# Image network with group norm, motif and selective state-space scan layers

A Trainium2 kernel in raw Bass, and a series of changes to it. Each change is traced through the code, then its result is given.

The scan layers process four images in tiles of 128 partitions by 1024 positions, three tiles to a group and two states to a group. For each group PE spreads the B rows into a PSUM buffer (`spread_b`) and the C rows half by half into a one-bank buffer (`spread_c`). For each tile ACT computes the decay with Exp, DVE multiplies `du2` by the B rows (`inject_tile`) and scans, the state is multiplied by the C rows, on the Pool engine in `cross_scan_layer`, and PE sums the result into `y_ps`. Counting semaphores such as `injected`, `b_ready`, `scanned` and `multiplied` order the engines, and some of their waits carry fixed offsets such as `INJECT0`. In `cross_scan_layer` the one-bank `side_ps` also serves the projections that prepare the next turn and finish the previous image, in an order numbered by `BankUses`.

## The inputs

The reference program's inputs, by name, type and shape:

~~~text
x: float32 [4, 32, 32, 96]
L0_conv_in_proj_weight: float32 [384, 96]
L0_conv_out_proj_weight: float32 [96, 192]
L0_conv_x_proj_weight: float32 [4, 44, 192]
L0_conv_dt_projs_weight: float32 [4, 192, 12]
L0_conv_dt_projs_bias: float32 [4, 192]
L0_conv_A_logs: float32 [768, 16]
L0_conv_Ds: float32 [768]
L0_conv_out_norm_weight: float32 [192]
L0_conv_out_norm_bias: float32 [192]
L2_conv_in_proj_w: float32 [384, 96]
L2_conv_in_proj_b: float32 [384]
L2_conv_conv_w: float32 [192, 1, 3, 3]
L2_conv_conv_b: float32 [192]
L2_conv_x_proj_w: float32 [38, 192]
L2_conv_dt_proj_w: float32 [192, 6]
L2_conv_dt_proj_b: float32 [192]
L2_conv_A_log: float32 [192, 16]
L2_conv_Ds: float32 [192]
L2_conv_ln_g: float32 [192]
L2_conv_ln_b: float32 [192]
L2_conv_out_proj_w: float32 [96, 192]
L2_conv_out_proj_b: float32 [96]
L3_conv_in_proj_weight: float32 [384, 96]
L3_conv_out_proj_weight: float32 [96, 192]
L3_conv_x_proj_weight: float32 [4, 44, 192]
L3_conv_dt_projs_weight: float32 [4, 192, 12]
L3_conv_dt_projs_bias: float32 [4, 192]
L3_conv_A_logs: float32 [768, 16]
L3_conv_Ds: float32 [768]
L3_conv_out_norm_weight: float32 [192]
L3_conv_out_norm_bias: float32 [192]
~~~

## The kernel

This version passes the check below. Parts that the changes do not touch are left out, as marked.

~~~python
from contextlib import ExitStack, contextmanager
import concourse.bass as bass
from concourse import mybir
F32 = mybir.dt.float32
BF16 = mybir.dt.bfloat16
ALU = mybir.AluOpType
ACT = mybir.ActivationFunctionType
B, H, W, C = 4, 32, 32, 96
L = H * W
DI = 192
NS = 16
HALF = 512
BLK = 64
NBLK = DI // BLK
NP = NS // 2
RING = 3
ROUND = 12582912.0
GN_EPS = 1e-5
def halves():
    return [(i, slice(i * HALF, (i + 1) * HALF)) for i in range(L // HALF)]
@contextmanager
def cleared(nc):
# ... lines 23 to 27 left out
def group_norm(nc, name, x_cm, g_cm, group_mean):
    with cleared(nc) as (ctx, sems):
        def sb(n, shape):
            return ctx.enter_context(nc.sbuf_tensor(f"{name}_{n}", shape, F32))
        def sem(n):
            sems.append(nc.alloc_semaphore(name=f"{name}_{n}"))
            return sems[-1]
# ... lines 35 to 43 left out
        ps = ctx.enter_context(nc.psum_tensor(f"{name}_ps", [C, 2, HALF], F32))
# ... lines 45 to 88 left out
def motif_layer(nc, x_cm, g_cm, ident, cols):
    with cleared(nc) as (ctx, sems):
        def sb(n, shape=(128, W, C)):
            return ctx.enter_context(nc.sbuf_tensor(f"motif_{n}", list(shape), F32))
        def sem(n):
            sems.append(nc.alloc_semaphore(name=f"motif_{n}"))
            return sems[-1]
        f, below, base, own, right, diag, cross, acc, val, rnd = (
            sb(n) for n in ("f", "below", "base", "own", "right", "diag", "cross", "acc", "val", "rnd"))
        ps = ctx.enter_context(nc.psum_tensor("motif_ps", [128, 8, HALF], F32))
# ... lines 99 to 134 left out
        R, S = H - 2, C - 2
# ... lines 136 to 175 left out
    def __init__(self, keys):
        self.index = {k: i for i, (k, _) in enumerate(keys)}
        self.buf = dict(keys)
        self.nth, count = {}, [0, 0]
        for k, b in keys:
            self.nth[k] = count[b]
            count[b] += 1
        self.count, self.total = count, len(keys)
def scan_layer(nc, name, x_cm, g_cm, ident, cols_e, hbm, orders, dirs, rank, eps):
    assert orders == dirs == 1
    NJ = -(-dirs * NBLK // 2)
    NT = dirs * NP * NBLK
    RANKS = dirs * rank
    INJECT0 = NBLK + 1
    rows_of = [min(128, dirs * DI - 128 * j) for j in range(NJ)]
    with cleared(nc) as (ctx, sems):
        def sb(n, shape, dt=F32):
            return ctx.enter_context(nc.sbuf_tensor(f"{name}_{n}", shape, dt))
        def sem(n):
            sems.append(nc.alloc_semaphore(name=f"{name}_{n}"))
            return sems[-1]
# ... lines 197 to 243 left out
        y_b = sb("y_b", [BLK, L])
        y_ps = ctx.enter_context(nc.psum_tensor(f"{name}_y_ps", [128, 3, HALF], F32))
        work0 = ctx.enter_context(nc.psum_tensor(f"{name}_work0", [128, L], F32))
        work1 = ctx.enter_context(nc.psum_tensor(f"{name}_work1", [128, L], F32))
        c_ps = ctx.enter_context(nc.psum_tensor(f"{name}_c_ps", [128, HALF], F32))
        work = [work0, work1]
        y_flat = y_ps[:, 0:2, :].rearrange("p a n -> p (a n)")
        (weights, set_up, consts, conved_s, u_ready, ranks_ready, bc_hi, bc_rest, bc_mid,
         bc_ready, sp_abs, sp_exp, sp_one, sp_log, sp_step, decay_ready, scanned, injected, b_ready, c_ready, c_copied,
         multiplied, y_added, y_free, y_out, y_summed, centred, squared, logged, rooted, scaled, affine, gated,
         silued, x_added) = (
            sem(s) for s in (
                "weights", "set_up", "consts", "conved", "u_ready", "ranks_ready",
# ... lines 257 to 268 left out
        def wait_work(eng, b, key):
            eng.wait_ge(work_ready, b * uses.total + uses.index[key] + 1)
        def free_work(ins, key):
            ins.then_inc(work_free[uses.buf[key]], 1)
        def turn(b, o):
            return b * orders + o
# ... lines 275 to 278 left out
        def _(sp):
            for t, key in loads:
                sp.dma_start(t[tuple(slice(None) for _ in t.shape)], hbm[key]).then_inc(weights, 16)
            with sp.Fori(0, B) as b:
                for o in range(orders):
                    it = turn(b, o)
                    sp.wait_ge(y_added, it * NT + RING)
                    for q in range(dirs * NBLK):
                        j, half = q // 2, q % 2
                        rows = slice(half * BLK, half * BLK + BLK)
                        sp.wait_ge(sp_step, (it * NJ + j) * 4 + 4)
                        for side in range(2):
                            to = slice(side * BLK, side * BLK + BLK)
                            sp.dma_start(delta2[to, q, :], delta[rows, j, :]).then_inc(delta2_in[q // NBLK], 16)
                            sp.dma_start(du2[to, q, :], du[rows, j, :]).then_inc(du2_in[q // NBLK], 16)
        @block.tensor
        def _(pe):
            pe.wait_ge(weights, 16 * len(loads))
            pe.wait_ge(set_up, n_setup)
            with pe.Fori(0, B) as b:
# ... lines 299 to 302 left out
                def product(key, rows, parts):
                    dst = claim(key)
                    for i, s in halves():
                        for n, (lhs, rhs) in enumerate(parts):
                            m = nc.tensor.matmul(dst[0:rows, s], lhs, rhs(i, s), start=(n == 0),
                                                 stop=(n == len(parts) - 1))
                    m.then_inc(work_ready, 1)
# ... lines 310 to 315 left out
                for o in range(orders):
# ... lines 317 to 339 left out
                    for i, s in halves():
                        nc.tensor.matmul(y_ps[i * BLK:(i + 1) * BLK, 2, :], skip_diag[0:BLK, o, 1, 0:BLK],
                                         u[0:BLK, 1, s], start=True, stop=False, skip_group_check=True)
                    def spread_b(g, d, p):
                        G = it * dirs * NP + g
                        pe.wait_ge(bc_ready, it * dirs + d + 1)
                        pe.wait_ge(injected, (G - 1) * NBLK + INJECT0)
                        for i, s in halves():
                            m = nc.tensor.matmul(work[g % 2][:, s], pick[:, 2 * p:2 * p + 2, :], bc[:, d, s],
                                                 start=True, stop=True)
                        m.then_inc(b_ready, 1)
                    def spread_c(g, d, p):
                        G = it * dirs * NP + g
                        for i, s in halves():
                            pe.wait_ge(c_copied, G * 2 + i + 1)
                            nc.tensor.matmul(c_ps[:, :], pick[:, NS + 2 * p:NS + 2 * p + 2, :], bc[:, d, s],
                                             start=True, stop=True).then_inc(c_ready, 1)
                    def sum_states(t, c):
                        pe.wait_ge(multiplied, it * NT + t + 1 + RING + 1)
                        for i, s in halves():
                            src = read[:, t % RING, s]
                            if c < 2:
                                lhs = fold[:, BLK * (1 - c):BLK * (1 - c) + 128]
                                m = nc.tensor.matmul(y_ps[:, i, :], lhs, src, start=False, stop=(t == NT - 2))
                            else:
                                m = nc.tensor.matmul(y_ps[i * BLK:(i + 1) * BLK, 2, :], fold[:, BLK:2 * BLK], src,
                                                     start=False, stop=(t == NT - 1), skip_group_check=True)
                        m.then_inc(y_added, 1)
                    for k in range(2):
                        last = [key for key in uses.buf if uses.buf[key] == k and key[1] == o and
                                key[0] in ("u", "ranks", "bc", "dt")][-1]
                        pe.wait_ge(work_free[k], b * uses.count[k] + uses.nth[last] + 2)
                    spread_b(0, 0, 0)
                    spread_b(1, 0, 1)
                    spread_c(0, 0, 0)
                    for t, (d, p, c) in enumerate(tiles):
                        g = t // NBLK
                        if c == 0:
                            if g + 2 < dirs * NP:
                                spread_b(g + 2, (g + 2) // NP, (g + 2) % NP)
                            if g + 1 < dirs * NP:
                                spread_c(g + 1, (g + 1) // NP, (g + 1) % NP)
                        sum_states(t, c)
                pe.wait_ge(y_summed, b + 1)
                product(("mean", 0, 0), 128, [(mean_w[:, :], lambda i, s: y_a[:, s]),
                                              (mean_w[0:BLK, :], lambda i, s: y_b[:, s])])
                pe.wait_ge(squared, b * 2 + 2)
                product(("var", 0, 0), 128, [(mean_w[:, :], lambda i, s: sp_e[:, s]),
# ... lines 388 to 393 left out
        def _(act):
            act.preload_act_table_set("natural_log_exp_and_others")
            act.wait_ge(weights, 16 * len(loads))
            nc.scalar.activation(a_neg[:, :, :, :], a_neg[:, :, :, :], ACT.Exp).then_inc(consts, 1)
            act.wait_ge(consts, 1)
            nc.scalar.mul(a_neg[:, :, :, :], a_neg[:, :, :, :], -1.0).then_inc(consts, 1)
            act.wait_ge(consts, 2)
            act.wait_ge(set_up, n_setup)
            with act.Fori(0, B) as b:
                for o in range(orders):
# ... lines 404 to 429 left out
                    wait_work(act, b, key)
                    nc.scalar.copy(ranks[:, :], work[uses.buf[key]][0:RANKS, :]).then_inc(ranks_ready, 1)
                    act.wait_ge(ranks_ready, it + 1)
                    act.sem_inc(work_free[uses.buf[key]], 1)
# ... lines 434 to 456 left out
                    def copy_c(g):
                        G = it * dirs * NP + g
# ... lines 459 to 506 left out
        def _(dve):
# ... lines 508 to 512 left out
            def setup(ins):
                n[0] += 1
                ins.then_inc(set_up, 1)
# ... lines 516 to 538 left out
            with dve.Fori(0, B) as b:
                for o in range(orders):
# ... lines 541 to 566 left out
                    for j in range(NJ):
# ... lines 568 to 578 left out
                        nc.vector.tensor_tensor(du[0:r, j, :], dl, u[0:r, j, :], ALU.mult).then_inc(sp_step, 1)
                    def inject_tile(t):
                        T, (d, p, c) = it * NT + t, tiles[t]
                        if p == 0 and c == 0:
                            dve.wait_ge(du2_in[d], (it + 1) * 16 * 2 * NBLK)
                        if c == 0:
                            dve.wait_ge(b_ready, it * dirs * NP + t // NBLK + 1)
                        dve.wait_ge(scanned, T - 1 + RING)
                        nc.vector.tensor_tensor(inject[:, t % 2, :], du2[:, d * NBLK + c, :], work[p % 2][:, :],
                                                ALU.mult).then_inc(injected, 1)
                    inject_tile(0)
                    for t, (d, p, c) in enumerate(tiles):
                        T = it * NT + t
                        if t + 1 < NT:
                            inject_tile(t + 1)
                        dve.wait_ge(injected, T + 1 + INJECT0)
                        dve.wait_ge(decay_ready, T + 1)
                        dve.wait_ge(multiplied, T + 2)
                        way = slice(None, None, 1 if d == 0 else -1)
                        nc.vector.tensor_tensor_scan(state[:, t % RING, way], decay[:, t % 2, way],
                                                     inject[:, t % 2, way], 0.0, ALU.mult, ALU.add).then_inc(scanned, 1)
                dve.wait_ge(y_out, 3 * orders * (b + 1))
                dve.sem_inc(y_summed, 1)
                key = ("mean", 0, 0)
                wait_work(dve, b, key)
                nc.vector.tensor_tensor(y_a[:, :], y_a[:, :], work[uses.buf[key]][:, :], ALU.subtract).then_inc(centred, 1)
                nc.vector.tensor_tensor(y_b[:, :], y_b[:, :], work[uses.buf[key]][0:BLK, :],
                                        ALU.subtract).then_inc(centred, 1)
# ... lines 607 to 619 left out
                nc.vector.scalar_tensor_tensor(out=xs, in0=work[uses.buf[key]][0:C, :], scalar=out_bias[:, 0:1],
                                               in1=xs, op0=ALU.add, op1=ALU.add).then_inc(x_added, 1)
                dve.wait_ge(x_added, b + 1)
                dve.sem_inc(work_free[uses.buf[key]], 1)
TURN_TILES = 2 * NP * NBLK
GROUPS = 2 * NP
DECAYS, STATES, READS = 2, 2, 3
LAG = 3
FINISH = {("z", 0): (1, 2), ("mean", 0): (4, 5), ("z", 1): (7, 8), ("var", 0): (10, 11), ("out", 0): (28, 29)}
PREPARE = [{("u", 0): (13, 14), ("u", 1): (16, 17), ("u", 2): (19, 20), ("bc", 0): (22, 23), ("bc", 1): (25, 26),
            ("dt", 0): (31, 32), ("dt", 1): (34, 35), ("dt", 2): (37, 38)},
           {("u", 0): (4, 5), ("u", 1): (7, 8), ("bc", 0): (10, 11), ("bc", 1): (16, 17), ("dt", 0): (19, 20),
            ("u", 2): (22, 23), ("dt", 1): (28, 29), ("dt", 2): (37, 38)}]
ACT_FINISH = {("square", 0): 10, ("square", 1): 11, ("silu", 0): 12, ("rstd", 0): 15, ("affine", 0): 18,
              ("affine", 1): 19}
ACT_PREPARE = [{("hi", 0): 27, ("mid", 0): 28, ("hi", 1): 30, ("mid", 1): 33, ("exp", 0): 36, ("one", 0): 36,
# ... lines 636 to 640 left out
DVE_FINISH = {("join", 0): 3, ("join", 1): 4, ("centre", 0): 8, ("centre", 1): 9, ("scale", 0): 16, ("scale", 1): 17,
              ("gate", 0): 20, ("gate", 1): 20, ("residual", 0): 34}
DVE_PREPARE = [{("rest", 0): 27, ("lo", 0): 29, ("rest", 1): 30, ("lo", 1): 33, ("fix", 0): 38, ("part", 0): 38,
# ... lines 644 to 648 left out
POOL_PREPARE = [{("delta", 0): 38, ("delta", 1): 41, ("delta", 2): 45},
                {("delta", 0): 36, ("delta", 1): 39, ("delta", 2): 45}]
FINISH_STEPS = {"square", "silu", "rstd", "affine", "join", "centre", "scale", "gate", "residual"}
def steps_at(t, turn, prepare, finish={}):
    table = {**(finish if turn.finish else {}), **prepare[turn.r]}
    return [key for key, at in table.items() if at == t]
def side_uses(r, finish):
    table = {**(FINISH if finish else {}), **PREPARE[r]}
    return sorted((t, key, i) for key, ts in table.items() for i, t in enumerate(ts))
class BankUses:
    def __init__(self):
        self.head = {(key, i): n for n, (_, key, i) in enumerate(side_uses(0, False))}
        self.n_head = len(self.head) + 2
        self.body = {}
        for first in (True, False):
            n, table = 0, {}
            for r in range(2):
                sides = side_uses(r, r == 0 and not first)
                for t in range(TURN_TILES):
                    if t % NBLK == 0:
                        for i in range(2):
                            table[r, "C", t // NBLK + 1, i] = n
                            n += 1
                    for at, key, i in sides:
                        if at == t:
                            table[r, key, i] = n
                            n += 1
            self.body[first] = (table, n)
    def base(self, b, first):
        if first:
            return self.n_head
        return b * self.body[False][1] + (self.n_head + self.body[True][1] - self.body[False][1])
def cross_scan_layer(nc, name, x_cm, g_cm, ident, cols_e, hbm, rank, eps):
    DIRS, NT, RANKS = 2, TURN_TILES, 32 + rank
    NJ = DIRS * NBLK // 2
    bank = BankUses()
    with cleared(nc) as (ctx, sems):
        def sb(n, shape, dt=F32):
            return ctx.enter_context(nc.sbuf_tensor(f"{name}_{n}", shape, dt))
        def sem(n):
            sems.append(nc.alloc_semaphore(name=f"{name}_{n}"))
            return sems[-1]
# ... lines 691 to 711 left out
        t_e, t_l, t_r, t_w = (sb(n, [128, L]) for n in ("t_e", "t_l", "t_r", "t_w"))
        delta = sb("delta", [128, NJ, L])
        du_01 = sb("du_01", [128, NJ - 1, L])
        du = [du_01[:, 0, :], du_01[:, 1, :], u[:, NJ - 1, :]]
        delta2 = sb("delta2", [128, DIRS * NBLK, L])
        du2 = sb("du2", [128, DIRS * NBLK, L])
        decay = sb("decay", [128, DECAYS, L])
        state = sb("state", [128, STATES, L])
        inject = sb("inject", [128, 2, L])
        read = sb("read", [128, READS, L])
        c_rows = sb("c_rows", [128, 2, L])
        y_a = sb("y_a", [128, L])
        y_b_ranks = sb("y_b_ranks", [BLK + RANKS, L])
        y_b, ranks = y_b_ranks[0:BLK, :], y_b_ranks[BLK:BLK + RANKS, :]
        e_of = [t_e, t_r, t_e]
        raw_of = [t_w, t_l]
        y_ps = ctx.enter_context(nc.psum_tensor(f"{name}_y_ps", [128, 3, HALF], F32))
        b_ps = [ctx.enter_context(nc.psum_tensor(f"{name}_b_ps{k}", [128, L], F32)) for k in range(2)]
        side_ps = ctx.enter_context(nc.psum_tensor(f"{name}_side_ps", [128, HALF], F32))
        y_flat = y_ps[:, 0:2, :].rearrange("p a n -> p (a n)")
        (weights, set_up, consts, ranked, side_ready, side_free, bc_hi, bc_rest, bc_mid, bc_ready, sp_abs, sp_exp, sp_one,
         sp_log, sp_part, sp_delta, sp_du, decay_ready, scanned, injected, b_ready, multiplied, y_added, y_free, y_out,
         joined, centred, squared, logged, rooted, scaled, affine, silued, gated, x_added) = (
            sem(s) for s in (
                "weights", "set_up", "consts", "ranked", "side_ready", "side_free", "bc_hi", "bc_rest", "bc_mid", "bc_ready",
                "sp_abs", "sp_exp", "sp_one", "sp_log", "sp_part", "sp_delta", "sp_du", "decay_ready", "scanned", "injected",
                "b_ready", "multiplied", "y_added", "y_free", "y_out", "joined", "centred", "squared", "logged",
                "rooted", "scaled", "affine", "silued", "gated", "x_added"))
        delta2_in = [sem(f"delta2_in{d}") for d in range(DIRS)]
        du2_in = [sem(f"du2_in{d}") for d in range(DIRS)]
        PER_DIR = 16 * 2 * NBLK
        MULT0, SCAN0, SUM0, INJECT0 = STATES + 2, DECAYS, READS, NBLK + 1
        class Turn:
            def __init__(self, b, r, first):
                self.b, self.r, self.first = b, r, first
                self.number = b * 2 + r
                self.finish = r == 0 and not first
                self.table, self.base = bank.body[first][0], bank.base(b, first)
                self.next = self.number + 1
                self.next_image = b if r == 0 else ((b + 1) % B)
                self.next_order = 1 - r
                self.done_image = b - 1 if self.finish else None
            def use(self, *key):
                return self.table[(self.r, *key)] + self.base
        class Head:
            next, next_image, next_order, done_image, finish = 0, 0, 0, None, False
            def use(self, key, i):
                return bank.head[key, i]
        class Tail:
            done_image, finish = B - 1, True
            base = bank.base(B, False)
            def use(self, key, i):
                order = [(k, h) for _, k, h in side_uses(0, True) if k in FINISH]
                return self.base + order.index((key, i))
        def over_turns(eng, turn):
            for r in range(2):
                turn(Turn(0, r, True))
            with eng.Fori(1, B) as b:
                for r in range(2):
                    turn(Turn(b, r, False))
        def wait_side(eng, n):
            eng.wait_ge(side_free, n + 2)
# ... lines 774 to 777 left out
        def _(sp):
            for t, key in loads:
                sp.dma_start(t[tuple(slice(None) for _ in t.shape)], hbm[key]).then_inc(weights, 16)
            def copy_blocks(n, q):
# ... lines 782 to 785 left out
                for side in range(2):
                    to = slice(side * BLK, side * BLK + BLK)
                    sp.dma_start(delta2[to, q, :], delta[rows, j, :]).then_inc(delta2_in[q // NBLK], 16)
                    sp.dma_start(du2[to, q, :], du[j][rows, :]).then_inc(du2_in[q // NBLK], 16)
            def copies(n, running):
                if running:
                    sp.wait_ge(y_added, n * NT - NT // 2 + SUM0)
                for q in range(NBLK):
                    copy_blocks(n, q)
                sp.wait_ge(y_added, n * NT + SUM0)
                for q in range(NBLK, 2 * NBLK):
                    copy_blocks(n, q)
# ... lines 798 to 803 left out
        def _(pe):
            pe.wait_ge(weights, 16 * len(loads))
            pe.wait_ge(set_up, n_setup)
            def g_half(image, order, i):
                img = g_cm[:, bass.ts(image, L)]
                if order == 0:
                    return img[:, i * HALF:(i + 1) * HALF]
                return img.rearrange("p (h w) -> p w h", w=W)[:, i * (W // 2):(i + 1) * (W // 2), :]
            def side(turn, key, i):
                kind, j = key
                n, s = turn.use(key, i), slice(i * HALF, (i + 1) * HALF)
                if kind == "u":
                    o = turn.next_order
                    rows, parts = 128, [(w_u[:, j * 128:(j + 1) * 128], g_half(turn.next_image, o, i))]
                elif kind == "bc":
                    k = turn.next_order * 2 + j
                    wait_side(pe, turn.use(("u", 1), 1))
                    rows, parts = 128, [(w_bc_a[:, k, :], u[:, 0, s]), (w_bc_b[:, k, :], u[0:BLK, 1, s])]
                elif kind == "dt":
                    pe.wait_ge(ranked, turn.next * 4 + 4)
                    rows, parts = 128, [(w_dt[:, turn.next_order, j * 128:(j + 1) * 128], ranks[:, s])]
                elif kind == "z":
                    rows, parts = 128, [(w_z[:, j * 128:(j + 1) * 128], g_half(turn.done_image, 0, i))]
                elif kind == "mean":
                    pe.wait_ge(joined, 2 * turn.done_image + 2)
                    rows, parts = 128, [(mean_w[:, :], y_a[:, s]), (mean_w[0:BLK, :], y_b[:, s])]
                elif kind == "var":
                    pe.wait_ge(squared, 2 * turn.done_image + 2)
                    rows, parts = 128, [(mean_w[:, :], t_e[:, s]), (mean_w[0:BLK, :], t_r[0:BLK, s])]
                else:
                    pe.wait_ge(gated, 2 * turn.done_image + 2)
                    rows, parts = C, [(w_o_a[:, :], y_a[:, s]), (w_o_b[:, :], y_b[:, s])]
                pe.wait_ge(side_free, n + 1)
                for k, (lhs, rhs) in enumerate(parts):
                    m = nc.tensor.matmul(side_ps[0:rows, :], lhs, rhs, start=(k == 0), stop=(k == len(parts) - 1))
                m.then_inc(side_ready, 1)
            def spread_b(number, order, g):
                d, p = g // NP, g % NP
                pe.wait_ge(bc_ready, number * 2 + d + 1)
                pe.wait_ge(injected, (number * GROUPS + g - 1) * NBLK + INJECT0)
                for i, s in halves():
                    m = nc.tensor.matmul(b_ps[g % 2][:, s], pick[:, 2 * p:2 * p + 2, :], bc[:, order, d, s],
                                         start=True, stop=True)
                m.then_inc(b_ready, 1)
            def spread_c(number, order, g, use):
                d, p = g // NP, g % NP
                pe.wait_ge(bc_ready, number * 2 + d + 1)
                for i, s in halves():
                    pe.wait_ge(side_free, use + i + 1)
                    nc.tensor.matmul(side_ps[:, :], pick[:, NS + 2 * p:NS + 2 * p + 2, :], bc[:, order, d, s],
                                     start=True, stop=True).then_inc(side_ready, 1)
            def turn_of(turn):
                o, number = turn.r, turn.number
                sides = side_uses(turn.r, turn.finish)
                for t, (d, p, c) in enumerate(tiles):
                    if c == 0:
                        def ahead(n):
                            g = t // NBLK + n
                            return (number, o, g) if g < GROUPS else (turn.next, turn.next_order, g - GROUPS)
                        spread_b(*ahead(2))
                        spread_c(*ahead(1), turn.use("C", t // NBLK + 1, 0))
                    for at, key, i in sides:
                        if at == t:
                            side(turn, key, i)
                    if t == 0:
                        pe.wait_ge(y_free, number + 1)
                    pe.wait_ge(multiplied, number * NT + t + 1 + MULT0)
                    for i, s in halves():
                        src = read[:, t % READS, s]
                        if c < 2:
                            lhs = fold[:, BLK * (1 - c):BLK * (1 - c) + 128]
                            m = nc.tensor.matmul(y_ps[:, i, :], lhs, src, start=(t == 0), stop=(t == NT - 2))
                        else:
                            m = nc.tensor.matmul(y_ps[i * BLK:(i + 1) * BLK, 2, :], fold[:, BLK:2 * BLK], src,
                                                 start=(t == 2), stop=(t == NT - 1), skip_group_check=True)
                    m.then_inc(y_added, 1)
                    if t == 3:
                        for i, s in halves():
                            nc.tensor.matmul(y_ps[:, i, :], skip_diag[:, o, 0, :], u[:, 0, s], start=False, stop=False)
                    if t == 6:
                        for i, s in halves():
                            nc.tensor.matmul(y_ps[i * BLK:(i + 1) * BLK, 2, :], skip_diag[0:BLK, o, 1, 0:BLK],
                                             u[0:BLK, 1, s], start=False, stop=False, skip_group_check=True)
            for _, key, i in side_uses(0, False):
                side(Head(), key, i)
            spread_b(0, 0, 0)
            spread_b(0, 0, 1)
            spread_c(0, 0, 0, bank.n_head - 2)
            over_turns(pe, turn_of)
            for _, key, i in side_uses(0, True):
                if key in FINISH:
                    side(Tail(), key, i)
        @block.scalar
        def _(act):
            act.preload_act_table_set("natural_log_exp_and_others")
            act.wait_ge(weights, 16 * len(loads))
            nc.scalar.activation(a_neg[:, :, :, :], a_neg[:, :, :, :], ACT.Exp).then_inc(consts, 1)
            act.wait_ge(consts, 1)
            nc.scalar.mul(a_neg[:, :, :, :], a_neg[:, :, :, :], -1.0).then_inc(consts, 1)
            act.wait_ge(consts, 2)
            act.wait_ge(set_up, n_setup)
            def take(turn, key, i):
# ... lines 906 to 908 left out
                if kind == "u":
                    if j == 2 and not isinstance(turn, Head):
                        act.wait_ge(du2_in[1], turn.next * PER_DIR)
                    ins = nc.scalar.copy(u[:, j, s], side_ps[:, :])
                elif kind == "bc":
# ... lines 914 to 917 left out
                elif kind == "dt":
                    bias = dt_bias[:, turn.next_order, j:j + 1]
                    if not isinstance(turn, Head):
                        for d in range(DIRS):
                            act.wait_ge(delta2_in[d], turn.next * PER_DIR)
                        act.wait_ge(sp_delta, turn.next * NJ)
                        act.wait_ge(sp_du, turn.next * NJ)
                    if j == 1 and turn.finish:
                        act.wait_ge(x_added, turn.done_image + 1)
                    if j == 2:
                        act.wait_ge(sp_delta, turn.next * NJ + 1)
                    nc.scalar.activation(e_of[j][:, s], side_ps[:, :], ACT.Abs, bias=bias).then_inc(sp_abs, 1)
                    ins = nc.scalar.activation(delta[:, j, s], side_ps[:, :], ACT.Relu, bias=bias)
# ... lines 931 to 938 left out
                else:
                    if not isinstance(turn, Tail):
                        act.wait_ge(sp_delta, turn.next * NJ)
                    ins = nc.scalar.copy(t_r[0:C, s], side_ps[0:C, :])
                ins.then_inc(side_free, 1)
            def step(turn, kind, j):
                if kind in FINISH_STEPS:
                    done = turn.done_image
                if kind == "square":
                    act.wait_ge(centred, 2 * done + 2)
                    if j == 0:
                        nc.scalar.activation(t_e[:, :], y_a[:, :], ACT.Square).then_inc(squared, 1)
                    else:
                        nc.scalar.activation(t_r[0:BLK, :], y_b[:, :], ACT.Square).then_inc(squared, 1)
                elif kind == "silu":
                    wait_side(act, turn.use(("z", 1), 1))
                    nc.scalar.activation(t_w[:, :], t_w[:, :], ACT.Silu).then_inc(silued, 1)
                    nc.scalar.activation(t_l[0:BLK, :], t_l[0:BLK, :], ACT.Silu).then_inc(silued, 1)
                    act.preload_act_table_set("natural_log_exp_and_others")
                elif kind == "rstd":
                    wait_side(act, turn.use(("var", 0), 1))
                    nc.scalar.activation(t_e[:, :], t_e[:, :], ACT.Exp, scale=-0.5).then_inc(rooted, 1)
                elif kind == "affine":
                    act.wait_ge(scaled, 2 * done + 2)
                    y, r = ((y_a, 128), (y_b, BLK))[j]
                    nc.scalar.activation(y[:, :], y[:, :], ACT.Identity, bias=norm_w[0:r, 1, j:j + 1],
                                         scale=norm_w[0:r, 0, j:j + 1]).then_inc(affine, 1)
                elif kind == "hi":
                    wait_side(act, turn.use(("bc", j), 1))
                    nc.scalar.copy(bc[:, turn.next_order, j, :], raw_of[j][:, :]).then_inc(bc_hi, 1)
                elif kind == "mid":
                    act.wait_ge(bc_rest, turn.next * 2 + j + 1)
                    nc.scalar.copy(bc[BLK:128, turn.next_order, j, :], raw_of[j][BLK:128, :]).then_inc(bc_mid, 1)
                elif kind == "exp":
                    act.wait_ge(sp_abs, (turn.next * NJ + j) * 2 + 2)
                    nc.scalar.activation(e_of[j][:, :], e_of[j][:, :], ACT.Exp, scale=-1.0).then_inc(sp_exp, 1)
                elif kind == "one":
                    n = turn.next * NJ + j
                    act.wait_ge(sp_exp, n + 1)
                    act.wait_ge(bc_ready, turn.next * 2 + 2)
                    if j > 0:
                        act.wait_ge(sp_part, n * 2)
                    nc.scalar.activation(t_w[:, :], e_of[j][:, :], ACT.Identity, bias=1.0).then_inc(sp_one, 1)
                else:
                    act.wait_ge(sp_one, turn.next * NJ + j + 1)
                    nc.scalar.activation(t_l[:, :], t_w[:, :], ACT.Ln).then_inc(sp_log, 1)
            def take_y(number, order):
                act.wait_ge(y_added, (number + 1) * NT + SUM0)
                to_a, to_b = (y_a, y_b) if order == 0 else (t_e, t_l)
                if order == 1:
# ... lines 989 to 994 left out
                act.sem_inc(y_free, 1)
            def copy_c(G, slot, use):
                act.wait_ge(multiplied, (G - 1) * NBLK + MULT0)
                for i, s in halves():
                    act.wait_ge(side_ready, use + i + 1)
                    nc.scalar.copy(c_rows[:, slot, s], side_ps[:, :]).then_inc(side_free, 1)
            def turn_of(turn):
                o, number = turn.r, turn.number
                sides = side_uses(turn.r, turn.finish)
                for t, (d, p, c) in enumerate(tiles):
                    if p == 0 and c == 0:
                        act.wait_ge(delta2_in[d], (number + 1) * PER_DIR)
                    act.wait_ge(scanned, number * NT + t - DECAYS + 1 + SCAN0)
                    nc.scalar.activation(decay[:, t % DECAYS, :], delta2[:, d * NBLK + c, :], ACT.Exp,
                                         scale=a_neg[:, o * 2 + d, c, p:p + 1]).then_inc(decay_ready, 1)
                    for at, key, i in sides:
                        if at == t - LAG:
                            take(turn, key, i)
                    if c == 0:
                        g = t // NBLK
                        if g > 0:
                            use = turn.use("C", g, 0)
                        else:
                            use = turn.base - 2 if o == 0 else bank.body[turn.first][0][0, "C", GROUPS, 0] + turn.base
                        copy_c(number * GROUPS + g, g % 2, use)
                    if t == 2 and not (turn.first and o == 0):
                        take_y(number - 1, 1 - o)
                    for kind, j in steps_at(t, turn, ACT_PREPARE, ACT_FINISH):
                        step(turn, kind, j)
# ... lines 1024 to 1048 left out
        def _(pool):
            def step(turn, kind, j):
                pool.wait_ge(sp_part, (turn.next * NJ + j) * 2 + 2)
                nc.gpsimd.tensor_tensor(delta[:, j, :], delta[:, j, :], e_of[j][:, :], ALU.subtract).then_inc(sp_delta, 1)
            def turn_of(turn):
                number = turn.number
                for t in range(NT):
                    g = t // NBLK
                    pool.wait_ge(scanned, number * NT + t + 1 + SCAN0)
                    if t % NBLK == 0:
                        if g > 0:
                            use = turn.use("C", g, 1)
                        else:
                            use = turn.base - 1 if turn.r == 0 else (
                                bank.body[turn.first][0][0, "C", GROUPS, 1] + turn.base)
                        wait_side(pool, use)
                    pool.wait_ge(y_added, number * NT + t - READS + 1 + SUM0)
                    nc.gpsimd.tensor_tensor(read[:, t % READS, :], state[:, t % STATES, :], c_rows[:, g % 2, :],
                                            ALU.mult).then_inc(multiplied, 1)
                    for kind, j in steps_at(t, turn, POOL_PREPARE):
                        step(turn, kind, j)
# ... lines 1070 to 1073 left out
        def _(dve):
# ... lines 1075 to 1079 left out
            def setup(ins):
                n[0] += 1
                ins.then_inc(set_up, 1)
# ... lines 1083 to 1100 left out
            def step(turn, kind, j):
                if kind in FINISH_STEPS:
                    done = turn.done_image
                    y, t_of, r = ((y_a, (t_e, t_r, t_w), 128), (y_b, (t_l, t_r, t_l), BLK))[j]
                if kind == "join":
                    dve.wait_ge(y_out, 6 * done + 6)
                    dst = y[:, :].rearrange("p (h w) -> p w h", w=W)
                    nc.vector.tensor_tensor(dst, dst, t_of[0][0:r, :].rearrange("p (w h) -> p w h", h=H),
                                            ALU.add).then_inc(joined, 1)
                elif kind == "centre":
                    wait_side(dve, turn.use(("mean", 0), 1))
                    nc.vector.tensor_tensor(y[:, :], y[:, :], t_r[0:r, :], ALU.subtract).then_inc(centred, 1)
                elif kind == "scale":
                    dve.wait_ge(rooted, done + 1)
                    nc.vector.tensor_tensor(y[:, :], y[:, :], t_e[0:r, :], ALU.mult).then_inc(scaled, 1)
                elif kind == "gate":
                    dve.wait_ge(affine, 2 * done + 2)
                    dve.wait_ge(silued, 2 * done + 2)
                    nc.vector.tensor_tensor(y[:, :], y[:, :], t_of[2][0:r, :], ALU.mult).then_inc(gated, 1)
                elif kind == "residual":
                    wait_side(dve, turn.use(("out", 0), 1))
                    xs = x_cm[:, bass.ts(done, L)]
                    nc.vector.tensor_tensor(xs, xs, t_r[0:C, :], ALU.add).then_inc(x_added, 1)
                elif kind == "rest":
                    dve.wait_ge(bc_hi, turn.next * 2 + j + 1)
                    raw = raw_of[j][BLK:128, :]
                    nc.vector.tensor_tensor(raw, raw, bc[BLK:128, turn.next_order, j, :],
                                            ALU.subtract).then_inc(bc_rest, 1)
                elif kind == "lo":
                    dve.wait_ge(bc_mid, turn.next * 2 + j + 1)
                    low = bc[96:128, turn.next_order, j, :]
                    nc.vector.tensor_tensor(low, raw_of[j][96:128, :], low, ALU.subtract).then_inc(bc_ready, 1)
                elif kind == "fix":
                    dve.wait_ge(sp_log, turn.next * NJ + j + 1)
                    nc.vector.scalar_tensor_tensor(out=t_w[:, :], in0=t_w[:, :], scalar=1.0, in1=t_l[:, :],
                                                   op0=ALU.subtract, op1=ALU.subtract).then_inc(sp_part, 1)
                elif kind == "du":
                    if not isinstance(turn, Head):
                        for d in range(DIRS):
                            dve.wait_ge(du2_in[d], turn.next * PER_DIR)
                    dve.wait_ge(sp_delta, turn.next * NJ + j + 1)
                    nc.vector.tensor_tensor(du[j], delta[:, j, :], u[:, j, :], ALU.mult).then_inc(sp_du, 1)
                else:
                    dve.wait_ge(sp_part, (turn.next * NJ + j) * 2 + 1)
                    nc.vector.scalar_tensor_tensor(out=e_of[j][:, :], in0=t_w[:, :], scalar=0.0, in1=e_of[j][:, :],
                                                   op0=ALU.max, op1=ALU.subtract).then_inc(sp_part, 1)
            def inject_tile(number, t):
                T, (d, p, c) = number * NT + t, tiles[t]
                if p == 0 and c == 0:
                    dve.wait_ge(du2_in[d], (number + 1) * PER_DIR)
                if c == 0:
                    dve.wait_ge(b_ready, number * GROUPS + t // NBLK + 1)
                dve.wait_ge(scanned, T - 1 + SCAN0)
                nc.vector.tensor_tensor(inject[:, t % 2, :], du2[:, d * NBLK + c, :], b_ps[p % 2][:, :],
                                        ALU.mult).then_inc(injected, 1)
            def turn_of(turn):
                number = turn.number
                for t, (d, p, c) in enumerate(tiles):
                    T = number * NT + t
                    inject_tile(number + (t + 1) // NT, (t + 1) % NT)
                    dve.wait_ge(injected, T + 1 + INJECT0)
                    dve.wait_ge(decay_ready, T + 1)
                    dve.wait_ge(multiplied, T - STATES + 1 + MULT0)
                    way = slice(None, None, 1 if d == 0 else -1)
                    nc.vector.tensor_tensor_scan(state[:, t % STATES, way], decay[:, t % DECAYS, way],
                                                 inject[:, t % 2, way], 0.0, ALU.mult, ALU.add).then_inc(scanned, 1)
                    for kind, j in steps_at(t, turn, DVE_PREPARE, DVE_FINISH):
                        step(turn, kind, j)
            for j in range(DIRS):
                step(Head(), "rest", j)
                step(Head(), "lo", j)
            for j in range(NJ):
                step(Head(), "fix", j)
                step(Head(), "part", j)
            for j in range(NJ):
                step(Head(), "du", j)
            inject_tile(0, 0)
            over_turns(dve, turn_of)
            for kind in ("join", "centre", "scale", "gate"):
                for j in range(2):
                    step(Tail(), kind, j)
            step(Tail(), "residual", 0)
def network(nc, hbm, out):
    with ExitStack() as ctx:
        def sb(n, shape):
            return ctx.enter_context(nc.sbuf_tensor(n, shape, F32))
# ... lines 1187 to 1192 left out
        loaded = ctx.enter_context(nc.semaphore("loaded"))
        stored = ctx.enter_context(nc.semaphore("stored"))
# ... lines 1195 to 1217 left out
            def _(sp):
                sp.dma_start(out, x_cm[:, :]).then_inc(stored, 16)
                sp.wait_ge(stored, 16)
def _ssm_arrays(np, n, in_w, out_w, xp, dtw, dtb, a_logs, ds, norm_w, norm_b, orders, dirs):
# ... lines 1222 to 1231 left out
    bc = np.stack([np.tile(xp[k, rank:].T, (1, 4)) for k in flat], 1)
# ... lines 1233 to 1254 left out
def kernel(**inputs):
# ... lines 1256 to 1283 left out
    hbm = {k[3:]: nc.dram_tensor(k, a.shape, mybir.dt.from_np(a.dtype), kind="ExternalInput").ap()
           for k, a in arrays.items()}
    out = nc.dram_tensor("out_y", [C, B * L], F32, kind="ExternalOutput").ap()
# ... lines 1287 to 1290 left out
~~~

## The check

Each version is built for the chip and then run in the instruction-level simulator with its race detector on. The run must end, and the outputs must be finite and agree with the reference within bounds. A version can fail by a data race (a PSUM bank conflict among them), a semaphore race, a deadlock, NaN or inf, wrong values, a read of memory that it has not written, or a refusal by the build. The simulator fills memory that was never written with NaN and refuses most reads of bytes that still belong to an earlier tile.

## Change 1, to the kernel above

~~~diff
--- before.py
+++ after.py
@@ -623,7 +623,7 @@
                 dve.sem_inc(work_free[uses.buf[key]], 1)
 TURN_TILES = 2 * NP * NBLK
 GROUPS = 2 * NP
-DECAYS, STATES, READS = 2, 2, 3
+SCAN0, STATES, READS = 2, 2, 3
 LAG = 3
 FINISH = {("z", 0): (1, 2), ("mean", 0): (4, 5), ("z", 1): (7, 8), ("var", 0): (10, 11), ("out", 0): (28, 29)}
 PREPARE = [{("u", 0): (13, 14), ("u", 1): (16, 17), ("u", 2): (19, 20), ("bc", 0): (22, 23), ("bc", 1): (25, 26),
@@ -715,7 +715,6 @@
         du = [du_01[:, 0, :], du_01[:, 1, :], u[:, NJ - 1, :]]
         delta2 = sb("delta2", [128, DIRS * NBLK, L])
         du2 = sb("du2", [128, DIRS * NBLK, L])
-        decay = sb("decay", [128, DECAYS, L])
         state = sb("state", [128, STATES, L])
         inject = sb("inject", [128, 2, L])
         read = sb("read", [128, READS, L])
@@ -726,7 +725,8 @@
         e_of = [t_e, t_r, t_e]
         raw_of = [t_w, t_l]
         y_ps = ctx.enter_context(nc.psum_tensor(f"{name}_y_ps", [128, 3, HALF], F32))
-        b_ps = [ctx.enter_context(nc.psum_tensor(f"{name}_b_ps{k}", [128, L], F32)) for k in range(2)]
+        b_ps = ctx.enter_context(nc.psum_tensor(f"{name}_b_ps", [128, L], F32))
+        decay_ps = ctx.enter_context(nc.psum_tensor(f"{name}_decay_ps", [128, L], F32))
         side_ps = ctx.enter_context(nc.psum_tensor(f"{name}_side_ps", [128, HALF], F32))
         y_flat = y_ps[:, 0:2, :].rearrange("p a n -> p (a n)")
         (weights, set_up, consts, ranked, side_ready, side_free, bc_hi, bc_rest, bc_mid, bc_ready, sp_abs, sp_exp, sp_one,
@@ -740,7 +740,7 @@
         delta2_in = [sem(f"delta2_in{d}") for d in range(DIRS)]
         du2_in = [sem(f"du2_in{d}") for d in range(DIRS)]
         PER_DIR = 16 * 2 * NBLK
-        MULT0, SCAN0, SUM0, INJECT0 = STATES + 2, DECAYS, READS, NBLK + 1
+        MULT0, SUM0, INJECT0 = STATES + 2, READS, NBLK + 1
         class Turn:
             def __init__(self, b, r, first):
                 self.b, self.r, self.first = b, r, first
@@ -840,9 +840,9 @@
             def spread_b(number, order, g):
                 d, p = g // NP, g % NP
                 pe.wait_ge(bc_ready, number * 2 + d + 1)
-                pe.wait_ge(injected, (number * GROUPS + g - 1) * NBLK + INJECT0)
+                pe.wait_ge(injected, (number * GROUPS + g) * NBLK + INJECT0)
                 for i, s in halves():
-                    m = nc.tensor.matmul(b_ps[g % 2][:, s], pick[:, 2 * p:2 * p + 2, :], bc[:, order, d, s],
+                    m = nc.tensor.matmul(b_ps[:, s], pick[:, 2 * p:2 * p + 2, :], bc[:, order, d, s],
                                          start=True, stop=True)
                 m.then_inc(b_ready, 1)
             def spread_c(number, order, g, use):
@@ -856,12 +856,12 @@
                 o, number = turn.r, turn.number
                 sides = side_uses(turn.r, turn.finish)
                 for t, (d, p, c) in enumerate(tiles):
+                    g = t // NBLK + 1
+                    ahead = (number, o, g) if g < GROUPS else (turn.next, turn.next_order, 0)
                     if c == 0:
-                        def ahead(n):
-                            g = t // NBLK + n
-                            return (number, o, g) if g < GROUPS else (turn.next, turn.next_order, g - GROUPS)
-                        spread_b(*ahead(2))
-                        spread_c(*ahead(1), turn.use("C", t // NBLK + 1, 0))
+                        spread_c(*ahead, turn.use("C", g, 0))
+                    if c == 1:
+                        spread_b(*ahead)
                     for at, key, i in sides:
                         if at == t:
                             side(turn, key, i)
@@ -887,7 +887,6 @@
             for _, key, i in side_uses(0, False):
                 side(Head(), key, i)
             spread_b(0, 0, 0)
-            spread_b(0, 0, 1)
             spread_c(0, 0, 0, bank.n_head - 2)
             over_turns(pe, turn_of)
             for _, key, i in side_uses(0, True):
@@ -1004,8 +1003,8 @@
                 for t, (d, p, c) in enumerate(tiles):
                     if p == 0 and c == 0:
                         act.wait_ge(delta2_in[d], (number + 1) * PER_DIR)
-                    act.wait_ge(scanned, number * NT + t - DECAYS + 1 + SCAN0)
-                    nc.scalar.activation(decay[:, t % DECAYS, :], delta2[:, d * NBLK + c, :], ACT.Exp,
+                    act.wait_ge(scanned, number * NT + t + SCAN0)
+                    nc.scalar.activation(decay_ps[:, :], delta2[:, d * NBLK + c, :], ACT.Exp,
                                          scale=a_neg[:, o * 2 + d, c, p:p + 1]).then_inc(decay_ready, 1)
                     for at, key, i in sides:
                         if at == t - LAG:
@@ -1151,21 +1150,24 @@
                 if c == 0:
                     dve.wait_ge(b_ready, number * GROUPS + t // NBLK + 1)
                 dve.wait_ge(scanned, T - 1 + SCAN0)
-                nc.vector.tensor_tensor(inject[:, t % 2, :], du2[:, d * NBLK + c, :], b_ps[p % 2][:, :],
+                nc.vector.tensor_tensor(inject[:, t % 2, :], du2[:, d * NBLK + c, :], b_ps[:, :],
                                         ALU.mult).then_inc(injected, 1)
             def turn_of(turn):
                 number = turn.number
                 for t, (d, p, c) in enumerate(tiles):
                     T = number * NT + t
-                    inject_tile(number + (t + 1) // NT, (t + 1) % NT)
+                    inject_tile(number, t)
+                    if t > 0:
+                        for kind, j in steps_at(t - 1, turn, DVE_PREPARE, DVE_FINISH):
+                            step(turn, kind, j)
                     dve.wait_ge(injected, T + 1 + INJECT0)
                     dve.wait_ge(decay_ready, T + 1)
                     dve.wait_ge(multiplied, T - STATES + 1 + MULT0)
                     way = slice(None, None, 1 if d == 0 else -1)
-                    nc.vector.tensor_tensor_scan(state[:, t % STATES, way], decay[:, t % DECAYS, way],
+                    nc.vector.tensor_tensor_scan(state[:, t % STATES, way], decay_ps[:, way],
                                                  inject[:, t % 2, way], 0.0, ALU.mult, ALU.add).then_inc(scanned, 1)
-                    for kind, j in steps_at(t, turn, DVE_PREPARE, DVE_FINISH):
-                        step(turn, kind, j)
+                for kind, j in steps_at(NT - 1, turn, DVE_PREPARE, DVE_FINISH):
+                    step(turn, kind, j)
             for j in range(DIRS):
                 step(Head(), "rest", j)
                 step(Head(), "lo", j)
@@ -1174,7 +1176,6 @@
                 step(Head(), "part", j)
             for j in range(NJ):
                 step(Head(), "du", j)
-            inject_tile(0, 0)
             over_turns(dve, turn_of)
             for kind in ("join", "centre", "scale", "gate"):
                 for j in range(2):
~~~

In cross_scan_layer the change gives decay a single PSUM buffer and b_ps a single copy, issues spread_b one group ahead at c == 1, and moves each inject_tile into its own tile's iteration, ahead of the previous tile's steps. Two things are to be checked: whether every scan that decay_ps waits for can finish while spread_c waits on side_free, and whether spread_b overwrites b_ps only after the group's last inject_tile read.

PE issues `spread_c` for group g at tile 3g-3. `side_ps` holds one half, so the second half waits until `copy_c` has freed the first, and ACT calls that at tile 3g, after that tile's decay. The decay waits for `number * NT + t + SCAN0`, so for the scans up to tile 3g-1. All of these belong to group g-1 or earlier, whose `spread_b` stands before this `spread_c` on PE. Of the injects, DVE puts only those up to `inject_tile(number, t)` ahead of scan t, and the steps stay between scan t-1 and scan t as before, so no read of group g's rows blocks them. Scan 3g-1 also needs the product of tile 3g-3, hence the sum of tile 3g-6; PE has issued sums through 3g-4.

Each multiply that reads `b_ps` adds one to `injected`. With `INJECT0` = 4, `spread_b` for group G waits for 3G such reads, ending with tile 3G-1. Tile 3G cannot supply one, because it waits for `b_ready` of G+1. PE comes to this wait at tile 3G-2, after `spread_c` for G, so scan 3G-1, and with it the read of tile 3G-1, is already done. PSUM holds 3+2+2+1 = 8 banks, so `decay_ps` and `b_ps` share none.

Verdict: it passes the check.

Result: the version passed the check.

## Change 2, on top of change 1

~~~diff
--- before.py
+++ after.py
@@ -1156,18 +1156,15 @@
                 number = turn.number
                 for t, (d, p, c) in enumerate(tiles):
                     T = number * NT + t
-                    inject_tile(number, t)
-                    if t > 0:
-                        for kind, j in steps_at(t - 1, turn, DVE_PREPARE, DVE_FINISH):
-                            step(turn, kind, j)
+                    inject_tile(number + (t + 1) // NT, (t + 1) % NT)
                     dve.wait_ge(injected, T + 1 + INJECT0)
                     dve.wait_ge(decay_ready, T + 1)
                     dve.wait_ge(multiplied, T - STATES + 1 + MULT0)
                     way = slice(None, None, 1 if d == 0 else -1)
                     nc.vector.tensor_tensor_scan(state[:, t % STATES, way], decay_ps[:, way],
                                                  inject[:, t % 2, way], 0.0, ALU.mult, ALU.add).then_inc(scanned, 1)
-                for kind, j in steps_at(NT - 1, turn, DVE_PREPARE, DVE_FINISH):
-                    step(turn, kind, j)
+                    for kind, j in steps_at(t, turn, DVE_PREPARE, DVE_FINISH):
+                        step(turn, kind, j)
             for j in range(DIRS):
                 step(Head(), "rest", j)
                 step(Head(), "lo", j)
@@ -1176,6 +1173,7 @@
                 step(Head(), "part", j)
             for j in range(NJ):
                 step(Head(), "du", j)
+            inject_tile(0, 0)
             over_turns(dve, turn_of)
             for kind in ("join", "centre", "scale", "gate"):
                 for j in range(2):
~~~

In cross_scan_layer the change makes inject_tile run one tile ahead of the scan again, with a first call before the turns, and puts the steps back after the scan. Two things are to be checked: whether inject_tile can get b_ready for a new group while spread_c waits on side_free and decay_ps on scanned, and whether spread_b's wait on injected covers every read of the single b_ps.

In the first turn PE reaches `spread_c` for group 1 at tile 0. `bank.n_head` is 18, so its halves are side uses 18 and 19. The first half goes into `side_ps`; the second waits until use 18 is freed. Only `copy_c` for group 1 frees it, and ACT calls that at tile 3, after the decay of tile 3. That decay overwrites the single `decay_ps` and waits for `t + SCAN0`, three scans past the offset: tiles 0, 1 and 2.

DVE opens iteration 2 with `inject_tile` for tile 3, where c == 0, so it waits for `b_ready` of 0 + 1 + 1 = 2. `spread_b(0, 0, 0)` gave one. The second `spread_b` is issued at c == 1, tile 1, behind the `spread_c` where PE stands. Scan 2 is queued behind that inject. PE waits for ACT's copy, ACT for scan 2, DVE for PE's spread.

The wait on `injected` is sound: group 1 asks for three reads past `INJECT0`, tiles 0 to 2, all of group 0's reads. DVE has issued them, but PE never gets there, and the circle stays closed.

Verdict: it deadlocks.

Result: the version deadlocked.

~~~text
DeadlockException: Deadlock detected!
simulate(): machine quiescent with 8 timeline(s) still parked — deadlock:
  Core 0: DVE waits for PE, PE waits for ACT, ACT waits for DVE.
  The program has branches, so an instruction said to be still to come may never run.
  Core 0: DVE is stuck at I-5673 (EventSemaphore, just before kernel.py:1153): L0_b_ready (Sem122) is 1 and must be >= 2. PE I-487 (Matmult, kernel.py:845) would add 1, but comes 6 instructions after I-479, where PE is stuck; 63 more instructions would add to it.
  Core 0: PE is stuck at I-479 (Matmult, kernel.py:853): L0_side_free (Sem107) is 19 and must be >= 20. ACT I-2682 (TensorCopy, kernel.py:999) would add 1, but comes 2 instructions after I-2679, where ACT is stuck; 211 more instructions would add to it.
[cut]
~~~

## Change 3, on top of change 1

~~~diff
--- before.py
+++ after.py
@@ -247,6 +247,7 @@
         work1 = ctx.enter_context(nc.psum_tensor(f"{name}_work1", [128, L], F32))
         c_ps = ctx.enter_context(nc.psum_tensor(f"{name}_c_ps", [128, HALF], F32))
         work = [work0, work1]
+        b_ps, inject_ps = work
         y_flat = y_ps[:, 0:2, :].rearrange("p a n -> p (a n)")
         (weights, set_up, consts, conved_s, u_ready, ranks_ready, bc_hi, bc_rest, bc_mid,
          bc_ready, sp_abs, sp_exp, sp_one, sp_log, sp_step, decay_ready, scanned, injected, b_ready, c_ready, c_copied,
@@ -343,9 +344,9 @@
                     def spread_b(g, d, p):
                         G = it * dirs * NP + g
                         pe.wait_ge(bc_ready, it * dirs + d + 1)
-                        pe.wait_ge(injected, (G - 1) * NBLK + INJECT0)
+                        pe.wait_ge(injected, G * NBLK + INJECT0)
                         for i, s in halves():
-                            m = nc.tensor.matmul(work[g % 2][:, s], pick[:, 2 * p:2 * p + 2, :], bc[:, d, s],
+                            m = nc.tensor.matmul(b_ps[:, s], pick[:, 2 * p:2 * p + 2, :], bc[:, d, s],
                                                  start=True, stop=True)
                         m.then_inc(b_ready, 1)
                     def spread_c(g, d, p):
~~~

In scan_layer the change names the two work buffers b_ps and inject_ps, makes spread_b write every group to b_ps, and raises its wait on injected by one group. Two things are to be checked: whether inject_tile, through work[p % 2], reads the buffer that spread_b filled for that group, and whether the raised injected wait can be met with spread_b still issued two groups ahead.

`b_ps, inject_ps = work` makes `b_ps` another name for `work0`, and `spread_b` now writes every group's B rows there. `inject_tile` is untouched and reads `work[p % 2][:, :]`. With `dirs` equal to 1, group g has p = g, as `spread_b(1, 0, 1)` shows, so group 1 reads `work1`. The diff uses `inject_ps` nowhere, so `spread_b` puts no B rows into `work1`. It holds an earlier product: the `last` line indexes a "u", "ranks", "bc" or "dt" key for each k in `range(2)`. `b_ready` still counts to 2, so DVE's wait passes and the read is ordered, but from the wrong buffer.

The raised wait asks, for group 1, for 3 + `INJECT0`: the three reads of group 0. `inject_tile(2)` needs no `b_ready` past the first and no scan past scan 0, so DVE can supply them. The wait decides when `work0` may be overwritten, and does not change which buffer DVE reads.

Groups 1, 3, 5 and 7 therefore multiply `du2` by a stale product. That is 12 of 24 tiles and 8 of 16 states per image, all scanned and summed into `y_ps`, so the output is wrong.

Verdict: it gives wrong values.

Result: the version gave wrong values.

~~~text
output 0 (4, 32, 32, 96): relative error 1.474e-01 (under 2e-2 is asked for); farthest at (0, 7, 8, 62): -5.6744537353515625 for 28.08224868774414
~~~
